# A change to a kernel

A Trainium2 kernel in raw Bass. Each change is traced through the code before it is run; then its result is given, and at the end why.

## The inputs

From the reference program:

~~~python
kernel_name = 'mk_conv_seq_d2_conv_nchw512_r2_78c13a'
~~~

The reference program's inputs, by name, type and shape:

~~~text
x: float32 [2, 256, 32, 32]
L0_conv_bn1_g: float32 [256]
L0_conv_bn1_b: float32 [256]
L0_conv_bn2_g: float32 [256]
L0_conv_bn2_b: float32 [256]
L0_conv_qw: float32 [8, 32, 32]
L0_conv_kw: float32 [8, 32, 32]
L0_conv_vw: float32 [8, 32, 32]
L0_conv_out_w: float32 [256, 256]
L0_conv_out_b: float32 [256]
L0_conv_off_dw_w: float32 [32, 1, 6, 6]
L0_conv_off_dw_b: float32 [32]
L0_conv_off_pw_w: float32 [2, 32]
L0_conv_cpb_w1: float32 [2, 64]
L0_conv_cpb_b1: float32 [64]
L0_conv_cpb_w2: float32 [64, 64]
L0_conv_cpb_b2: float32 [64]
L0_conv_cpb_w3: float32 [64, 1]
L0_conv_cpb_b3: float32 [1]
L0_conv_mlp_w1: float32 [1024, 256]
L0_conv_mlp_b1: float32 [1024]
L0_conv_mlp_w2: float32 [256, 1024]
L0_conv_mlp_b2: float32 [256]
L1_conv_W_qkv: float32 [256, 768]
L1_conv_b_qkv: float32 [768]
L1_conv_W_out: float32 [256, 256]
L1_conv_b_out: float32 [256]
~~~

## The kernel

This version passes the check below. Parts that the changes do not touch are left out, as marked.

~~~python
import concourse.bass as bass
from concourse import mybir
from contextlib import ExitStack
import numpy as np
P = 128
B, C, H, W = 2, 256, 32, 32
N = H * W
CT = C // P
T = B * CT
NH, D = 8, 32
G = B * NH
HP = P // D
KD = 8
J = KD * KD
FT = 4 * C // P
TAPS, STRIDE = 6, 4
PADW, PADR = W + 2, 36
CH = 64
HALF = N // 2
NK = N // P
BN_INV = 1.0 / float(np.sqrt(np.float32(1.0 + 1e-5)))
SCALE = D ** -0.5
CHUNKS, PAIRS = 8, 32
PIECE = 16
AHEADQ, AHEAD1 = 2, 6
HRING, H2RING, BURST, ZRING = 4, 8, 4, 3
PARTS_S = [0, 0, 1, 1, 0, 2]
PARTS_W = [0, 1, 0, 1, 2, 0]
NR = len(PARTS_S)
KROWS = 32 + 16 + NR + 3
Q_STACK, K_STACK = [0, 0, 1], [0, 1, 0]
ROWS = D * len(Q_STACK)
HEADS3, PRING, AHEAD_MAX = 3, 6, 13
QUARTER = N // 4
WS_POOL = 4
SLOTS = G * NK
VEC = {}
# ... lines 38 to 43 left out
NVEC = _at
def build(nc, d, out):
    fp32, bf16, fp16, fp32r = mybir.dt.float32, mybir.dt.bfloat16, mybir.dt.float16, mybir.dt.float32r
    i32 = mybir.dt.int32
    ALU, ACT, AX = mybir.AluOpType, mybir.ActivationFunctionType, mybir.AxisListType
    ctx = ExitStack()
    with ctx:
        def sb(name, shape, dt=fp32):
            return ctx.enter_context(nc.sbuf_tensor(name, shape, dt))
        def sem(name):
            return ctx.enter_context(nc.semaphore(name))
        def dram(name, shape, dt):
            return nc.dram_tensor(name, shape, dt, kind="Internal").ap()
# ... lines 57 to 66 left out
        X = sb("X", [P, T, N])
        XN = sb("XN", [P, T, N])
# ... lines 69 to 76 left out
        wout = late[:, CT * 3 * C:CT * 4 * C].rearrange("p (t n) -> p t n", t=CT)
        bv = sb("bv", [P, NH, D])
        sc = sb("sc", [P, 4])
        pwl = sb("pwl", [P, T, 2, G])
# ... lines 81 to 93 left out
        S = sb("S", [P, G, CHUNKS, W], bf16)
        raw = sb("raw", [P, 2, J // 2 * W])
        U = [late[:, 3 * N + HALF * i:3 * N + HALF * (i + 1)] for i in range(2)]
        V2 = [late[:, 4 * N:4 * N + HALF], sb("V21", [P, HALF])]
        BT = sb("BT", [P, G, HALF])
# ... lines 99 to 121 left out
        ps = ctx.enter_context(nc.psum_tensor("ps", [P, 8 * 512], fp32))
        def bank(i, n=1):
            return ps[:, 512 * i:512 * (i + n)]
        z2 = [bank(2 * i, 2) for i in range(ZRING)]
        V1 = bank(6)
        zb = bank(7)
        def v(name, i=0, n=1):
            a = VEC[name][0] + i
            return vec[:, a:a + n]
        ld_vec, ld_bd, ld_w1, ld_late, ld_w2 = (sem(x) for x in ("ld_vec", "ld_bd", "ld_w1", "ld_late", "ld_w2"))
        ld_x = [sem(f"ld_x{b}") for b in range(B)]
        cleared = sem("cleared")
        dve_chain = sem("dve_chain")
        scales_ready, xn_ready, q_ready, q_saved = (sem(x) for x in ("scales_ready", "xn_ready", "q_ready", "q_saved"))
        xT_ready, xT_saved, conv_ready, gelu_ready = (sem(x) for x in ("xT_ready", "xT_saved", "conv_ready", "gelu_ready"))
        pwl_ready, pw_ready, off_ready, gxy_ready = (sem(x) for x in ("pwl_ready", "pw_ready", "off_ready", "gxy_ready"))
        grid_out, grid_in, w1p_ready, wl1_ready, wl1_saved = (sem(x) for x in ("grid_out", "grid_in", "w1p_ready", "wl1_ready", "wl1_saved"))
        pn_ready, ln_ready, sparts_ready, s_in = (sem(x) for x in ("pn_ready", "ln_ready", "sparts_ready", "s_in"))
        s_out = [sem(f"s_out{a}") for a in range(3)]
        ws_ready, kv_ready, kv_saved, k_ready, v_ready, k_saved, v_saved = (
            sem(x) for x in ("ws_ready", "kv_ready", "kv_saved", "k_ready", "v_ready", "k_saved", "v_saved"))
        abs_ready, hat_ready, ws_pool = sem("abs_ready"), sem("hat_ready"), sem("ws_pool")
        q_copied, qk_ready = sem("q_copied"), sem("qk_ready")
        raw_in, u_ready, v_ready1, z1_added, h1_ready, z2_ready, h2_ready, l3_done = (
            sem(x) for x in ("raw_in", "u_ready", "v_ready1", "z1_added", "h1_ready", "z2_ready", "h2_ready", "l3_done"))
        sf_ready, sf_out, fold_ready, fold_saved, neg_ready = (
            sem(x) for x in ("sf_ready", "sf_out", "fold_ready", "fold_saved", "neg_ready"))
        bias_saved, w3_ready = sem("bias_saved"), sem("w3_ready")
        max_found, max_moved, sum_found, sum_inverted = (sem(x) for x in ("max_found", "max_moved", "sum_found", "sum_inverted"))
        shifted, exped, normed, aT_ready, aT_saved, o_ready, o_saved = (
            sem(x) for x in ("shifted", "exped", "normed", "aT_ready", "aT_saved", "o_ready", "o_saved"))
        y_ready, x1_ready, xn2_ready, hid_ready, hid_saved, m_ready, x2_ready = (
            sem(x) for x in ("y_ready", "x1_ready", "xn2_ready", "hid_ready", "hid_saved", "m_ready", "x2_ready"))
        p_ready, f_hi, f_lo = (sem(x) for x in ("p_ready", "f_hi", "f_lo"))
        parts_out = [sem("parts_out0"), sem("parts_out1")]
        rec_done, qw_scaled, kv_cleared = sem("rec_done"), sem("qw_scaled"), sem("kv_cleared")
        vv_ready, vv_saved = sem("vv_ready"), sem("vv_saved")
        st_in = [sem(f"st_in{i}") for i in range(HEADS3)]
        added, sums_done = sem("added"), sem("sums_done")
        m_hi, m_lo, m_out, m_in, rT_in, ones_ready = sem("m_hi"), sem("m_lo"), sem("m_out"), sem("m_in"), sem("rT_in"), sem("ones_ready")
        sc_ready, mx_ready, st_ready, pr_ready, pv_done, o_done = (
            sem(x) for x in ("sc_ready", "mx_ready", "st_ready", "pr_ready", "pv_done", "o_done"))
        fin_ready, fin_saved, stored = (sem(x) for x in ("fin_ready", "fin_saved", "stored"))
        V = big[:, 0:4, :].rearrange("p a b -> p (a b)").rearrange("p (n j d) -> p n j d", j=NK, n=G)
        rT = XN
        qk3 = sb("qk3", [P, 2, N], fp32r)
        part = [[XN[:, 2 * i + a, :].bitcast(fp32r) for a in range(2)] for i in range(2)]
        QS = [h1h[:, 2 * i:2 * i + 2, :].rearrange("p a b -> p (a b)") for i in range(2)] + [qk3[:, 0, :]]
        KS = [h1l[:, 2 * i:2 * i + 2, :].rearrange("p a b -> p (a b)") for i in range(2)] + [qk3[:, 1, :]]
        PT = [big[:, 4 + i, :] for i in range(PRING)]
        PSUMS = [big[:, 11, :], BT[:, 14:16, :].rearrange("p a b -> p (a b)")]
        OT = [big[:, 10, QUARTER * i:QUARTER * (i + 1)] for i in range(2)]
        orec = [big[:, 10, QUARTER * i:QUARTER * (i + 1)] for i in (2, 3)]
        amax = [sb(f"amax{i}", [P, NK]) for i in range(HEADS3)]
        mparts = [sb(f"mparts{i}", [P, 2, NK], fp32r) for i in range(HEADS3)]
        ones = sb("ones", [P, D])
        out_v = out.rearrange("b (c p) n -> p b c n", p=P)
        x_v = d["x"].rearrange("b (c p) n -> p b c n", p=P)
        block = ctx.enter_context(nc.Block())
        @block.sync
        def _(sp):
            sp.dma_start(vec[:, :], d["vecs"]).then_inc(ld_vec, 16)
            for b in range(B):
                sp.dma_start(X[:, CT * b:CT * (b + 1), :], x_v[:, b]).then_inc(ld_x[b], 16)
            sp.dma_start(ident[:, :], d["ident"]).then_inc(ld_vec, 16)
            sp.dma_start(gridj[:, :], d["gridj"]).then_inc(ld_vec, 16)
            sp.dma_start(gridq[:, :], d["gridq"]).then_inc(ld_vec, 16)
            for h in range(2):
                sp.dma_start(w2[CH * h:CH * (h + 1), :], d["cw2"]).then_inc(ld_w2, 16)
            sp.dma_start(perm[:, :], d["perm"]).then_inc(ld_w2, 16)
            sp.wait_ge(cleared, 3)
            for w, src in ((qw, "qwT"), (kw, "kwT"), (vw, "vwT")):
                for h in range(HP):
                    sp.dma_start(w[D * h:D * (h + 1), :, D * h:D * (h + 1)],
                                 d[src].rearrange("(t h) c o -> h c t o", h=HP)[h]).then_inc(ld_bd, 16)
            sp.wait_ge(gxy_ready, 1)
            sp.dma_start(grid_d, gxy[:, :]).then_inc(grid_out, 16)
            sp.wait_ge(grid_out, 16)
            sp.dma_start(gb[:, :, :].rearrange("p a b -> p (a b)"),
                         grid_d.rearrange("a b -> (a b)").partition_broadcast(P)).then_inc(grid_in, 16)
            sv = s_d.rearrange("a g (m n) -> a m g n", m=8)
            sf = s_f.rearrange("(c g) n -> g c n", c=2)
            def load_raw(g):
                for x in range(2):
                    sp.dma_start(raw[CH * x:CH * (x + 1), :, :], sf[g][:, N * x:N * (x + 1)].partition_broadcast(CH)).then_inc(raw_in, 16)
            def send(a):
                sp.wait_ge(sparts_ready, a + 1)
                sp.dma_start(s_d[a], spt[a][G:2 * G, :]).then_inc(s_out[a], 16)
            def place(r):
                sp.dma_start(S[r:r + 113:16, :, :, :].rearrange("p g a b -> p g (a b)"), sv[PARTS_S[r]]).then_inc(s_in, 16)
# ... lines 212 to 235 left out
                sp.wait_ge(u_ready, 4 * g)
                sp.wait_ge(v_ready1, 2 * g)
                load_raw(g)
            def send_parts(n):
                which, t = n % 2, n // 2
                dst = (q_d, k_d)[which]
                for a, ready in enumerate((f_hi, f_lo)):
                    sp.wait_ge(ready, n + 1)
                    sp.dma_start(dst[a, P * t:P * (t + 1), :], part[which][a].bitcast(fp32)).then_inc(parts_out[which], 16)
            def load_head(n):
                i = n % HEADS3
                for r in range(len(Q_STACK)):
                    sp.dma_start(QS[i][D * r:D * (r + 1), :].bitcast(fp32), q_d[Q_STACK[r], D * n:D * (n + 1), :]).then_inc(st_in[i], 16)
                    sp.dma_start(KS[i][D * r:D * (r + 1), :].bitcast(fp32), k_d[K_STACK[r], D * n:D * (n + 1), :]).then_inc(st_in[i], 16)
            def move_max(n):
                sp.wait_ge(m_lo, n + 1)
                sp.dma_start(m_d[n].rearrange("a (q t) -> q a t", t=NK), mparts[n % HEADS3][:, :, :].bitcast(fp32)).then_inc(m_out, 16)
                sp.wait_ge(m_out, 16 * (n + 1))
                sp.dma_start(QS[n % HEADS3][ROWS:ROWS + 2, :].bitcast(fp32), m_d[n]).then_inc(m_in, 16)
            def place_head(n):
                sp.wait_ge(o_done, n + 1)
                row, t = D * (n % HP), n // HP
                for c in range(4):
                    sp.dma_start(rT[row:row + D, t, QUARTER * c:QUARTER * (c + 1)], OT[n % 2][D * c:D * (c + 1), :]).then_inc(rT_in, 16)
            for n in range(4):
                send_parts(n)
            for i in range(2):
                sp.wait_ge(parts_out[i], 32 * 2)
            for n in range(HEADS3):
                load_head(n)
            for n in range(4, 2 * T):
                send_parts(n)
            for i in range(2):
                sp.wait_ge(parts_out[i], 32 * T)
            move_max(0)
            for n in range(1, G):
                if n + 2 < G:
                    if n >= 2 or n + 2 >= HEADS3:
                        sp.wait_ge(st_ready, NK * (n + 2 - HEADS3 + 1))
                    load_head(n + 2)
                move_max(n)
                place_head(n - 1)
            place_head(G - 1)
            for n in range(T):
                for hf in range(2):
                    sp.wait_ge(fin_saved, 2 * n + hf + 1)
                    sp.dma_start(out_v[:, n // CT, n % CT, HALF * hf:HALF * (hf + 1)],
                                 X[:, n, HALF * hf:HALF * (hf + 1)]).then_inc(stored, 16)
            sp.wait_ge(stored, 16 * 2 * T)
        @block.gpsimd
        def _(pool):
            for m in (qw[:, :, :], kw[:, :, :], vw[:, :, :], qpad[:, :, :], pwl[:, :, :, :]):
                pool.memset(m, 0.0).then_inc(cleared, 1)
            for m in (ks[:, :, :, :], vs[:, :, :, :]):
                pool.memset(m, 0.0).then_inc(kv_cleared, 1)
            pool.wait_ge(ld_vec, 64)
            for i in range(2):
                pool.tensor_copy(S[:, 8 * i:8 * (i + 1), :, :].rearrange("p g a b -> p (g a) b"),
                                 v("one_rows").unsqueeze(2).to_broadcast((P, 8 * CHUNKS, W))).then_inc(cleared, 1)
            pool.wait_ge(q_saved, 2 * T)
            pool.wait_ge(xT_ready, 2 * T)
            for t in range(T):
                row = PADR * t + 1
                pool.tensor_copy(XN[:, t, :].rearrange("p (a b) -> p a b", b=W), qpad[:, row:row + H, 1:1 + W]).then_inc(q_copied, 1)
            for k in range(WS_POOL):
                pool.wait_ge(hat_ready, k + 2)
                pool.tensor_tensor(wsm[:, k, :], wsm[:, k, :], hx[:, :], ALU.mult).then_inc(ws_pool, 1)
            pool.wait_ge(kv_ready, 1)
            for m in range(1, PAIRS * G, 2):
                c, w, hf = m % PAIRS // 4, m % 4 // 2, m % 2
                if m % PIECE == 1:
                    pool.wait_ge(u_ready, 2 * (m // PIECE + 1))
                if m >= HRING:
                    pool.wait_ge(z2_ready, m - HRING + 1)
                if m >= 2:
                    pool.wait_ge(h1_ready, m - 1)
                shape, i = (P, 2, HALF // W, W), m // PIECE % 2
                r5 = "p (w y c q) -> p w y c q"
                u, a = (x[:, :].rearrange(r5, w=2, y=2, c=4)[:, w, :, c % 4, :] for x in (U[i], V2[i]))
                pool.tensor_tensor(h1[m % HRING].rearrange("p (y a b) -> p y a b", y=2, b=W), u.unsqueeze(2).to_broadcast(shape),
                                   a[:, :, HALF // W * hf:HALF // W * (hf + 1)].unsqueeze(3).to_broadcast(shape),
                                   ALU.add).then_inc(z1_added, 1)
            for u in range(G):
                pr = prob[u % 4].rearrange("p (i j) -> p i j", j=J)
                pool.wait_ge(sum_inverted, u + 1)
                pool.tensor_tensor(pr, pr, srec[u % 2][:, :].unsqueeze(2).to_broadcast((P, NK, J)), ALU.mult).then_inc(normed, 1)
            pool.wait_ge(ld_late, 16 * 6)
            pool.tensor_scalar(wqkv[:, :, 0:C], wqkv[:, :, 0:C], SCALE, None, ALU.mult).then_inc(qw_scaled, 1)
            pool.tensor_scalar(v("bq", 0, CT), v("bq", 0, CT), SCALE, None, ALU.mult).then_inc(qw_scaled, 1)
            pool.memset(ones[:, :], 1.0).then_inc(ones_ready, 1)
            pool.wait_ge(ones_ready, 1)
            for i in range(HEADS3):
                pool.tensor_copy(KS[i][ROWS:ROWS + 2, :], ones[ROWS:ROWS + 2, 0:1].to_broadcast((2, N))).then_inc(ones_ready, 1)
            pool.wait_ge(ones_ready, 1 + HEADS3)
            def max_parts(n):
                pool.wait_ge(mx_ready, NK * (n + 1))
                if n >= HEADS3:
                    pool.wait_ge(m_out, 16 * (n - HEADS3 + 1))
                hi, lo = (mparts[n % HEADS3][:, a, :] for a in range(2))
                pool.tensor_copy(hi, amax[n % HEADS3][:, :]).then_inc(m_hi, 1)
                pool.wait_ge(m_hi, n + 1)
                pool.tensor_tensor(lo, amax[n % HEADS3][:, :], hi.bitcast(fp32), ALU.subtract).then_inc(m_lo, 1)
            max_parts(0)
            for j in range(SLOTS // 2):
                if j % 4 == 1 and j // 4 + 1 < G:
                    max_parts(j // 4 + 1)
                pool.wait_ge(pr_ready, 2 * j + 2)
                if j >= 2:
                    pool.wait_ge(sums_done, j - 1)
                pool.tensor_tensor(PSUMS[j % 2], PT[2 * j % PRING], PT[(2 * j + 1) % PRING], ALU.add).then_inc(added, 1)
        @block.scalar
        def _(act):
# ... lines 348 to 365 left out
            for i in range(NK + 1):
                dst, src, pixel = (hx[:, :], gb[:, 0, :], v("px")) if i == 0 else (wsm[:, i - 1, :], gb[:, 1, :], v("py", i - 1))
                act.activation(dst, src, ACT.Abs, scale=-1.0, bias=pixel).then_inc(abs_ready, 1)
                act.wait_ge(abs_ready, i + 1)
                act.activation(dst, dst, ACT.Relu, scale=-1.0, bias=1.0).then_inc(hat_ready, 1)
            def piece(p, d):
                half = HALF // 4 * (p % 2)
                return raw[:, d, :].rearrange("p (k n) -> p k n", k=4)[:, :, half:half + HALF // 4]
            def first_sums(p):
                act.wait_ge(raw_in, 32 * (p // 2 + 1))
                if p >= 2:
                    act.wait_ge(h1_ready, PIECE * (p - 1))
                act.activation(U[p % 2][:, :].rearrange("p (k n) -> p k n", k=4), piece(p, 0), ACT.Identity,
                               scale=v("cw1x")).then_inc(u_ready, 1)
                act.activation(V2[p % 2][:, :].rearrange("p (k n) -> p k n", k=4), piece(p, 1), ACT.Identity,
                               scale=v("cw1y"), bias=v("cb1")).then_inc(u_ready, 1)
            def first_bounds(p):
                if p > 0:
                    act.wait_ge(h1_ready, PIECE * p - 1)
                act.activation(V1.rearrange("p (k n) -> p k n", k=4), piece(p, 1), ACT.Identity, scale=neg[:, 0:1],
                               bias=neg[:, 1:2]).then_inc(v_ready1, 1)
# ... lines 387 to 402 left out
            def relu2(m):
                act.activation(h2[m % H2RING], z2[m % ZRING], ACT.Relu, bias=v("cb2") if m % 2 else 0.0).then_inc(h2_ready, 1)
            for m in range(PAIRS * G):
                act.wait_ge(z2_ready, m + 1)
# ... lines 407 to 414 left out
            for u in range(G + 2):
                if u < G:
                    act.wait_ge(shifted, u + 1)
                    act.activation(prob[u % 4], prob[u % 4], ACT.Exp).then_inc(exped, 1)
                if u >= 2:
                    e = u - 2
                    t, i = e // 4, e % 4
                    act.wait_ge(aT_ready, e + 1)
                    if i == 0 and t >= 2:
                        act.wait_ge(o_ready, t - 1)
                    act.activation(att[t % 2][:, :, :, P * i:P * (i + 1)], bank(2 + e % 2).rearrange("p (h c q) -> p h c q", h=2, c=2),
                                   ACT.Identity).then_inc(aT_saved, 1)
                    if i == 1 and t >= 1:
                        act.wait_ge(o_ready, t)
                        act.activation(ao[:, t - 1, :], bank(4 + 2 * ((t - 1) % 2), 2), ACT.Identity).then_inc(o_saved, 1)
# ... lines 430 to 432 left out
                for ct in range(CT):
                    b, hf = n // 2, n % 2
                    act.wait_ge(x1_ready, CT * n + ct + 1)
                    act.activation(XN[:, CT * b + ct, HALF * hf:HALF * (hf + 1)], X[:, CT * b + ct, HALF * hf:HALF * (hf + 1)],
                                   ACT.Identity, scale=sc[:, CT + ct:CT + ct + 1], bias=v("bn2_b", ct)).then_inc(xn2_ready, 1)
            for n in range(T):
                for f in range(FT):
                    act.wait_ge(hid_ready, FT * n + f + 1)
                    act.activation(hm[:, f, :], bank(f % 4), ACT.Gelu, bias=v("mlp_b1", f)).then_inc(hid_saved, 1)
            act.wait_ge(qw_scaled, 2)
            for n in range(2 * T):
                which, t = n % 2, n // 2
                i = n % 2
                act.wait_ge(p_ready, n + 1)
                if n >= 2:
                    act.wait_ge(f_lo, n - 1)
                    act.wait_ge(parts_out[i], 32 * (n // 2))
                act.activation(part[i][0], bank(2 * i, 2), ACT.Identity, bias=v(("bq", "bk")[which], t % CT)).then_inc(f_hi, 1)
            for s in range(SLOTS):
                act.wait_ge(st_ready, s + 1)
                if s >= PRING:
                    act.wait_ge(pv_done, s - PRING + 1)
                    act.wait_ge(added, (s - PRING) // 2 + 1)
                act.activation(PT[s % PRING], bank(2 + 2 * (s % 2), 2), ACT.Exp).then_inc(pr_ready, 1)
        @block.vector
        def _(dve):
            chain = [0]
            def link(ins):
                chain[0] += 1
                ins.then_inc(dve_chain, 1)
                dve.wait_ge(dve_chain, chain[0])
            dve.wait_ge(ld_vec, 64)
            dve.tensor_scalar(sc[:, 0:CT], v("bn1_g", 0, CT), BN_INV, None, ALU.mult).then_inc(scales_ready, 1)
            dve.tensor_scalar(sc[:, CT:2 * CT], v("bn2_g", 0, CT), BN_INV, None, ALU.mult)
            dve.tensor_scalar(neg[:, :], v("cw1y", 0, 2), -1.0, None, ALU.mult).then_inc(neg_ready, 1)
            dve.wait_ge(fold_ready, 1)
            dve.tensor_copy(w1s[:, :], bank(7)[0:2, 0:CH]).then_inc(fold_saved, 1)
            dve.wait_ge(fold_saved, 1)
            link(dve.tensor_copy(w1p[:, 0, :], w1s[:, :]))
            link(dve.tensor_tensor(w1r[:, :], w1s[:, :], w1p[:, 0, :], ALU.subtract))
            link(dve.tensor_copy(w1p[:, 1, :], w1r[:, :]))
            link(dve.tensor_tensor(w1p[:, 2, :], w1r[:, :], w1p[:, 1, :], ALU.subtract))
            dve.tensor_copy(w1f[:, :, :], w1p[:, :, :]).then_inc(w1p_ready, 1)
            dve.wait_ge(cleared, 5)
            for h in range(HP):
                for t in range(T):
                    last = dve.tensor_copy(pwl[D * h:D * (h + 1), t, :, HP * t + h], vec[D * h:D * (h + 1), VEC["pw"][0]:VEC["pw"][0] + 2])
            last.then_inc(pwl_ready, 1)
            for r in range(2 * T):
                t, hf = r // 2, r % 2
                dve.wait_ge(q_ready, r + 1)
                row = PADR * t + 1 + (H // 2) * hf
                dve.tensor_copy(qpad[:, row:row + H // 2, 1:1 + W], bank(r).rearrange("p (a b) -> p a b", b=W)).then_inc(q_saved, 1)
            dve.wait_ge(q_saved, 2 * T)
            for tap in range(TAPS * TAPS):
                ky, kx = tap // TAPS, tap % TAPS
                src = qpad[:, ky:ky + STRIDE * (T * 9 - 1) + 1:STRIDE, kx:kx + STRIDE * (KD - 1) + 1:STRIDE]
                if tap == 0:
                    link(dve.tensor_scalar(conv[:, :, :], src, v("dw_w", 0), None, ALU.mult))
                else:
                    link(dve.scalar_tensor_tensor(conv[:, :, :], src, v("dw_w", tap), conv[:, :, :], ALU.mult, ALU.add))
            dve.sem_inc(conv_ready, 1)
# ... lines 495 to 502 left out
            link(dve.tensor_tensor(pos.rearrange(r3, j=J), gridq[:, :].unsqueeze(1).to_broadcast(shape),
                                   npos[:, :].unsqueeze(2).to_broadcast(shape), ALU.subtract))
            dve.tensor_scalar(pp, pos, 0.0, None, ALU.max).then_inc(pn_ready, 1)
            dve.tensor_scalar(pn, pos, -1.0, 0.0, ALU.mult, ALU.max).then_inc(pn_ready, 1)
            link(dve.memset(w3s[:, :], 0.0))
            for h in range(2):
# ... lines 509 to 526 left out
            def bound1(m):
                c, w, hf = m % PAIRS // 4, m % 4 // 2, m % 2
                shape = (P, 2, HALF // W, W)
                r5 = "p (w y c q) -> p w y c q"
                u, b = (x.rearrange(r5, w=2, y=2, c=4)[:, w, :, c % 4, :] for x in (U[m // PIECE % 2][:, :], V1))
                dve.tensor_tensor(h1[m % HRING].rearrange("p (y a b) -> p y a b", y=2, b=W), u.unsqueeze(2).to_broadcast(shape),
                                  b[:, :, HALF // W * hf:HALF // W * (hf + 1)].unsqueeze(3).to_broadcast(shape), ALU.max).then_inc(h1_ready, 1)
            def relu1(m):
                dve.wait_ge(z1_added, m // 2 + 1)
                dve.tensor_scalar(h1[m % HRING], h1[m % HRING], 0.0, None, ALU.max).then_inc(h1_ready, 1)
            dve.sem_inc(bias_saved, 1)
            dve.wait_ge(kv_ready, 1)
            for m in range(PAIRS * G + AHEAD1):
                if m < PAIRS * G:
# ... lines 541 to 543 left out
                    if m % 2 == 1:
                        relu1(m)
                    else:
                        if m >= HRING:
                            dve.wait_ge(z2_ready, m - HRING + 1)
                        bound1(m)
                g = (m - AHEAD1 + 1) // PAIRS - 1
                if g >= 0 and (m - AHEAD1 + 1) % PAIRS == 0:
                    dve.wait_ge(l3_done, PAIRS // BURST * (g + 1))
                    dve.tensor_copy(BT[:, g, :], zb).then_inc(bias_saved, 1)
            dve.wait_ge(bias_saved, G + 1)
            shape = (P, NK, J)
            for u in range(G + 1):
                if u < G:
                    sim = bank(u % 2).rearrange("p (i j) -> p i j", j=J)
                    dve.wait_ge(qk_ready, u + 1)
                    dve.tensor_reduce(smax[u % 2][:, :], sim, AX.X, ALU.max).then_inc(max_found, 1)
                if u >= 1:
                    pr = prob[(u - 1) % 4].rearrange("p (i j) -> p i j", j=J)
                    dve.wait_ge(exped, u)
                    dve.tensor_reduce(ssum[(u - 1) % 2][:, :], pr, AX.X, ALU.add).then_inc(sum_found, 1)
                if u < G:
                    dve.wait_ge(max_found, u + 1)
# ... lines 567 to 580 left out
                for ct in range(CT):
                    r = CT * n + ct
                    xs = X[:, CT * b + ct, HALF * hf:HALF * (hf + 1)]
                    dve.wait_ge(y_ready, r + 1)
                    dve.scalar_tensor_tensor(xs, bank(r % 4), v("out_b", ct), xs, ALU.add, ALU.add).then_inc(x1_ready, 1)
            for n in range(T):
                b, hf = n // 2, n % 2
                for ct in range(CT):
                    r = CT * n + ct
                    xs = X[:, CT * b + ct, HALF * hf:HALF * (hf + 1)]
                    dve.wait_ge(m_ready, r + 1)
                    dve.wait_ge(xn2_ready, r + 1)
                    dve.scalar_tensor_tensor(xs, bank(4 + r % 4), v("mlp_b2", ct), xs, ALU.add, ALU.add).then_inc(x2_ready, 1)
            def value(n):
                b, jt = n // NK, n % NK
                dve.wait_ge(vv_ready, n + 1)
                dve.tensor_tensor(V[:, NH * b:NH * (b + 1), jt, :], bank(4 + n % 4)[:, 0:C].rearrange("p (n d) -> p n d", d=D),
                                  bv[:, :, :], ALU.add).then_inc(vv_saved, 1)
            def maxes(x):
                n, it = x // NK, x % NK
                dve.wait_ge(sc_ready, x + 1)
                if it == 0 and n >= HEADS3:
                    dve.wait_ge(m_lo, n - HEADS3 + 1)
                dve.tensor_reduce(amax[n % HEADS3][:, it:it + 1], bank(0, 2), AX.X, ALU.max, negate=True).then_inc(mx_ready, 1)
            def divide(n):
                dve.wait_ge(pv_done, NK * (n + 1))
                dve.wait_ge(sums_done, NK // 2 * (n + 1))
                dve.reciprocal(orec[n % 2], bank(6 + n % 2)[:, QUARTER:2 * QUARTER]).then_inc(rec_done, 1)
                dve.wait_ge(rec_done, n + 1)
                if n >= 2:
                    dve.wait_ge(rT_in, 64 * (n - 1))
                dve.tensor_tensor(OT[n % 2], bank(6 + n % 2)[:, 0:QUARTER], orec[n % 2], ALU.mult).then_inc(o_done, 1)
            dve.wait_ge(qw_scaled, 2)
            for n in range(2 * T):
                which, t = n % 2, n // 2
                i = n % 2
                dve.wait_ge(f_hi, n + 1)
                dve.scalar_tensor_tensor(part[i][1], bank(2 * i, 2), v(("bq", "bk")[which], t % CT), part[i][0].bitcast(fp32),
                                         ALU.add, ALU.subtract).then_inc(f_lo, 1)
            for x in range(NK):
                value(2 * x)
                value(2 * x + 1)
                maxes(x)
            for x in range(NK, SLOTS + 2 * NK + 1):
                if x < SLOTS:
                    maxes(x)
                n = (x - NK - AHEAD_MAX - 3) // NK
                if n >= 0 and (x - NK - AHEAD_MAX - 3) % NK == 0:
                    divide(n)
            for n in range(2 * T):
                b, ct, hf = n // 4, n // 2 % 2, n % 2
                xs = X[:, CT * b + ct, HALF * hf:HALF * (hf + 1)]
                dve.wait_ge(fin_ready, n + 1)
                dve.scalar_tensor_tensor(xs, bank(n % 4), v("b_out", ct), xs, ALU.add, ALU.add).then_inc(fin_saved, 1)
        @block.tensor
        def _(pe):
            pe.wait_ge(ld_vec, 64)
            pe.wait_ge(ld_w2, 16 * 3)
            pe.matmul(bank(7)[0:2, 0:CH], v("cw1y", 0, 2)[0:CH, :], w2[0:CH, :], start=True, stop=False)
            pe.matmul(bank(7)[0:2, 0:CH], v("zero", 0, 2)[0:CH, :], ident[0:CH, 0:CH], start=False, stop=True).then_inc(fold_ready, 1)
            pe.wait_ge(ld_bd, 16 * 3 * HP)
            for t in range(T):
# ... lines 643 to 645 left out
                for hf in range(2):
                    pe.matmul(bank(2 * t + hf), qw[:, t % CT, :], XN[:, t, HALF * hf:HALF * (hf + 1)],
                              start=True, stop=True).then_inc(q_ready, 1)
            pe.wait_ge(ld_vec, 64)
            for r in range(2 * T):
# ... lines 651 to 671 left out
            for k in range(NK):
                if k < WS_POOL:
                    pe.wait_ge(ws_pool, k + 1)
                else:
                    pe.wait_ge(ws_ready, k + 1 - WS_POOL)
                for t in range(T):
                    for h in range(HP):
                        g = HP * t + h
                        last = pe.matmul(ps[D * h:D * (h + 1), 512 + J * t:512 + J * (t + 1)],
                                         xnT[:, t, P * k + D * h:P * k + D * (h + 1)], wsm[:, k, J * g:J * (g + 1)],
                                         start=(k == 0 and t == 0), stop=(k == NK - 1), skip_group_check=True)
            last.then_inc(kv_ready, 1)
            pe.wait_ge(kv_saved, 1)
            for t in range(T):
                last = pe.matmul(bank(2)[:, J * t:J * (t + 1)], kw[:, t % CT, :], kvs[:, t, :], start=True, stop=True)
            last.then_inc(k_ready, 1)
            for t in range(T):
                for i in range(2):
                    last = pe.matmul(bank(3)[J * i:J * (i + 1), P * t:P * (t + 1)], kvs[:, t, :], vw[:, t % CT, :],
                                     start=True, stop=True)
            last.then_inc(v_ready, 1)
            def offset(m):
                g, c, w, hf = m // PAIRS, m % PAIRS // 4, m % 4 // 2, m % 2
                rows = HALF // W
                for y in range(2):
                    for x in range(2):
                        pe.matmul(z2[m % ZRING][CH * y:CH * (y + 1), HALF * x:HALF * (x + 1)],
                                  wl1[CH * x:CH * x + KROWS, 2 * w + y, :],
                                  S[CH * x:CH * x + KROWS, g, c, rows * hf:rows * (hf + 1)].unsqueeze(2).to_broadcast((KROWS, rows, W)),
                                  start=True, stop=False, skip_group_check=True)
            def layer2(m):
                for y in range(2):
                    for x in range(2):
                        last = pe.matmul(z2[m % ZRING][CH * y:CH * (y + 1), HALF * x:HALF * (x + 1)], w2[CH * x:CH * (x + 1), :],
                                         h1[m % HRING][CH * x:CH * (x + 1), HALF * y:HALF * (y + 1)],
                                         start=(m % 2 == 1), stop=True, skip_group_check=True)
                last.then_inc(z2_ready, 1)
            def layer3(m):
                a = 31 - 2 * (m % PAIRS // 2)
                for k in range(4):
                    last = pe.matmul(zb[32 * k:32 * (k + 1), :], w3s[:, a:a + 32],
                                     h2[(m + k // 2) % H2RING][:, HALF * (k % 2):HALF * (k % 2 + 1)],
                                     start=(m % PAIRS == 0), stop=(m % PAIRS == PAIRS - 2))
                return last
            pe.wait_ge(w3_ready, 1)
            pe.wait_ge(wl1_saved, 1)
# ... lines 718 to 720 left out
            for m in range(PAIRS * G + AHEADQ):
# ... lines 722 to 728 left out
                n = m - AHEADQ + 1
                if n > 0 and n % BURST == 0:
                    if n % PAIRS == BURST:
                        pe.wait_ge(bias_saved, n // PAIRS + 1)
# ... lines 733 to 736 left out
            def sims(u):
                t, i = u // 4, u % 4
                if u >= 2:
                    pe.wait_ge(shifted, u - 1)
                sim = bank(u % 2).rearrange("p (f h j) -> p f h j", f=2, h=HP)
                for h in range(HP):
                    pe.matmul(sim[:, :, h, :], BT[:, HP * t + h, P * i:P * (i + 1)], perm[:, :],
                              start=(h == 0), stop=False, skip_group_check=True)
                for hf in range(2):
                    last = pe.matmul(bank(u % 2)[:, 256 * hf:256 * (hf + 1)], XN[:, t, P * (4 * hf + i):P * (4 * hf + i + 1)],
                                     ks[:, t, :, :].rearrange("p h j -> p (h j)"), start=False, stop=True, skip_group_check=True)
                last.then_inc(qk_ready, 1)
            def values(t):
                pe.wait_ge(aT_saved, 4 * (t + 1))
                if t >= 2:
                    pe.wait_ge(o_saved, t - 1)
                for hf in range(2):
                    for c in range(2):
                        a = 512 * (4 + 2 * (t % 2) + hf)
                        last = pe.matmul(ps[2 * D * c:2 * D * (c + 1), a:a + HALF], vs[:, t, c, :], att[t % 2][:, hf, c, :],
                                         start=True, stop=True)
                last.then_inc(o_ready, 1)
            pe.wait_ge(h2_ready, PAIRS * G)
# ... lines 760 to 765 left out
            for u in range(G):
                if u + 2 < G:
                    sims(u + 2)
                if u % 4 == 0 and u > 0:
                    values(u // 4 - 1)
                pe.wait_ge(normed, u + 1)
# ... lines 772 to 779 left out
            for n in range(T):
                b, hf = n // 2, n % 2
                for ct in range(CT):
                    r = CT * n + ct
                    if r >= 4:
                        pe.wait_ge(x1_ready, r - 3)
                    for kt in range(CT):
                        last = pe.matmul(bank(r % 4), outw[:, kt, P * ct:P * (ct + 1)], ao[:, CT * b + kt, HALF * hf:HALF * (hf + 1)],
                                         start=(kt == 0), stop=(kt == CT - 1))
                    last.then_inc(y_ready, 1)
            pe.wait_ge(x1_ready, 2 * T)
            for n in range(T):
                b, hf = n // 2, n % 2
                pe.wait_ge(xn2_ready, CT * (n + 1))
                for f in range(FT):
                    r = FT * n + f
                    if r >= 4:
                        pe.wait_ge(hid_saved, r - 3)
                    for kt in range(CT):
                        last = pe.matmul(bank(f % 4), m1[:, kt, P * f:P * (f + 1)], XN[:, CT * b + kt, HALF * hf:HALF * (hf + 1)],
                                         start=(kt == 0), stop=(kt == CT - 1))
                    last.then_inc(hid_ready, 1)
                for ct in range(CT):
# ... lines 803 to 813 left out
            pe.wait_ge(qw_scaled, 2)
            for n in range(2 * T):
                which, t = n % 2, n // 2
                b, mt = t // CT, t % CT
                if n >= 2:
                    pe.wait_ge(f_lo, n - 1)
                for hf in range(2):
                    for kt in range(CT):
                        last = pe.matmul(bank(2 * (n % 2) + hf), wv[:, kt, which, P * mt:P * (mt + 1)],
                                         X[:, CT * b + kt, HALF * hf:HALF * (hf + 1)], start=(kt == 0), stop=(kt == CT - 1))
                last.then_inc(p_ready, 1)
            def value(n):
                b, jt = n // NK, n % NK
                if n >= 4:
                    pe.wait_ge(vv_saved, n - 3)
                for kt in range(CT):
                    last = pe.matmul(bank(4 + n % 4)[:, 0:C], X[:, CT * b + kt, P * jt:P * (jt + 1)], wv[:, kt, 2, :],
                                     start=(kt == 0), stop=(kt == CT - 1))
                last.then_inc(vv_ready, 1)
            def along(x):
                n, it = x // NK, x % NK
                if it == 0:
                    pe.wait_ge(st_in[n % HEADS3], 96 * (n // HEADS3 + 1))
                if x >= 1:
                    pe.wait_ge(mx_ready, x)
                for hf in range(2):
                    last = pe.matmul(bank(hf), QS[n % HEADS3][0:ROWS, it:it + NK * (P - 1) + 1:NK],
                                     KS[n % HEADS3][0:ROWS, HALF * hf:HALF * (hf + 1)], start=True, stop=True)
                last.then_inc(sc_ready, 1)
            def across(s):
                n, kt = s // NK, s % NK
                if kt == 0:
                    pe.wait_ge(m_in, 16 * (n + 1))
                if s >= 2:
                    pe.wait_ge(pr_ready, s - 1)
                for hf in range(2):
                    last = pe.matmul(bank(2 + 2 * (s % 2) + hf), KS[n % HEADS3][0:ROWS + 2, P * kt:P * (kt + 1)],
                                     QS[n % HEADS3][0:ROWS + 2, HALF * hf:HALF * (hf + 1)], start=True, stop=True)
                last.then_inc(st_ready, 1)
            def weigh(s):
                n, kt = s // NK, s % NK
                if kt == 0 and n >= 2:
                    pe.wait_ge(o_done, n - 1)
                pe.wait_ge(pr_ready, s + 1)
                for c in range(4):
                    last = pe.matmul(bank(6 + n % 2)[D * c:D * (c + 1), 0:QUARTER], V[:, n, kt, :],
                                     PT[s % PRING][:, QUARTER * c:QUARTER * (c + 1)],
                                     start=(kt == 0), stop=(kt == NK - 1), skip_group_check=True)
                last.then_inc(pv_done, 1)
            def sums(j):
                n = j // (NK // 2)
                pe.wait_ge(added, j + 1)
                for c in range(4):
                    last = pe.matmul(bank(6 + n % 2)[D * c:D * (c + 1), QUARTER:2 * QUARTER], ones[:, :],
                                     PSUMS[j % 2][:, QUARTER * c:QUARTER * (c + 1)],
                                     start=False, stop=(j % (NK // 2) == NK // 2 - 1), skip_group_check=True)
                last.then_inc(sums_done, 1)
            pe.wait_ge(f_lo, 2 * T)
            for x in range(NK):
                value(2 * x)
                value(2 * x + 1)
                along(x)
            for x in range(NK, AHEAD_MAX):
                along(x)
            pe.wait_ge(vv_saved, 2 * NK)
            pe.wait_ge(ones_ready, 1 + HEADS3)
            for s in range(SLOTS + 4):
                if s < SLOTS:
                    across(s)
                if s + AHEAD_MAX < SLOTS:
                    along(s + AHEAD_MAX)
                if s % 2 == 1:
                    if 0 <= s - 3 < SLOTS:
                        weigh(s - 3)
                        weigh(s - 2)
                    if s >= 5:
                        sums((s - 5) // 2)
            pe.wait_ge(mx_ready, SLOTS)
            pe.wait_ge(pr_ready, SLOTS)
            for n in range(2 * T):
                b, ct, hf = n // 4, n // 2 % 2, n % 2
                if n % 4 == 0:
                    pe.wait_ge(rT_in, 64 * NH * (b + 1))
                if n >= 4:
                    pe.wait_ge(fin_saved, n - 3)
                for kt in range(CT):
                    last = pe.matmul(bank(n % 4), wout[:, kt, P * ct:P * (ct + 1)], rT[:, CT * b + kt, HALF * hf:HALF * (hf + 1)],
                                     start=(kt == 0), stop=(kt == CT - 1))
                last.then_inc(fin_ready, 1)
def kernel(**inputs):
    import numpy as _np
    import concourse.bacc as _bacc
    from concourse import mybir as _mybir
    from concourse.bass_utils import run_bass_kernel_spmd as _run
    a = {k: _np.asarray(v) for k, v in inputs.items()}
    L0, L1 = "L0_conv_", "L1_conv_"
    def col(x):
        return x.reshape(-1, P).T
    def rep(x, n):
        return _np.tile(x, (n, 1))
    bqkv = a[L1 + "b_qkv"].reshape(NH, 3, D)
    part = _np.arange(P)
    vecs = _np.concatenate([
        col(a[L0 + "bn1_g"]), col(a[L0 + "bn1_b"]), col(a[L0 + "bn2_g"]), col(a[L0 + "bn2_b"]), col(a[L0 + "out_b"]),
        col(a[L0 + "mlp_b2"]), col(a[L1 + "b_out"]), col(a[L0 + "mlp_b1"]),
        rep(a[L0 + "off_dw_w"].reshape(D, TAPS * TAPS), HP), rep(a[L0 + "off_dw_b"].reshape(D, 1), HP),
# ... lines 920 to 932 left out
    perm = _np.zeros((P, P), _np.float32)
    for row in range(P):
        k, c, w, y = row // 32, row % 32 // 4, row % 4 // 2, row % 2
        perm[row, J * (k // 2) + 8 * (4 * (k % 2) + 2 * w + y) + c] = 1.0
    j = _np.arange(J)
    gq = (2.0 * _np.arange(W, dtype=_np.float32) / _np.float32(W - 1) - 1.0).astype(_np.float32)
    arrays = {
        "x": a["x"].reshape(B, C, N), "vecs": vecs, "ident": _np.eye(P, dtype=_np.float32),
        "gridj": _np.concatenate([_np.tile(j % KD, (G, 1)), _np.tile(j // KD, (G, 1))]).astype(_np.float32),
        "gridq": _np.tile(gq, (2 * G, 1)),
# ... lines 943 to 945 left out
        "out_wT": a[L0 + "out_w"].T, "m1T": a[L0 + "mlp_w1"].T, "m2T": a[L0 + "mlp_w2"].T,
        "wqkv": a[L1 + "W_qkv"].reshape(C, NH, 3, D).transpose(0, 2, 1, 3).reshape(C, 3 * C), "wout": a[L1 + "W_out"], "bv": bqkv[:, 2],
    }
    arrays = {k: _np.ascontiguousarray(v) for k, v in arrays.items()}
    nc = _bacc.Bacc("TRN2", target_bir_lowering=False, num_devices=1)
    d = {k: nc.dram_tensor("in_" + k, v.shape, _mybir.dt.from_np(v.dtype), kind="ExternalInput").ap() for k, v in arrays.items()}
    out = nc.dram_tensor("out", (B, C, N), _mybir.dt.float32, kind="ExternalOutput").ap()
    build(nc, d, out)
    r = _run(nc, [{"in_" + k: v for k, v in arrays.items()}], core_ids=[0])
    return _np.asarray(r.results[0]["out"]).reshape(B, C, H, W)
~~~

## The check

Each version is built for the chip and then run in the instruction-level simulator with its race detector on. The run must end, and the outputs must be finite and agree with the reference within bounds. A version can fail by a data race, a semaphore race, a deadlock, NaN or inf, wrong values, a read of memory that it has not written, or a refusal by the build. The simulator fills memory that was never written with NaN and refuses most reads of bytes that still belong to an earlier tile. The race detector takes semaphore waits and drains, with what follows from them, as order. Queue order serves between TensorE's matmuls and transposes, except in the row-tile case below; on another engine it does not order a compute instruction's write after an earlier compute instruction's read, whatever the distance. It also counts as data races, when nothing orders them, two engines on one PSUM bank and 32-partition quadrant, reads included; two matmuls from different row tiles of one tiling mode into one bank and quadrant; and two Pool instructions in which different Q7 cores both read or both write the same 16 partitions, the cores being counted from each operand's start partition. A wait on an engine's compute instruction covers its earlier compute instructions. Most reads of SBUF or PSUM bytes last written under another tensor's name are refused, padding included.

## Change 1, to the kernel above

~~~diff
--- before.py
+++ after.py
@@ -177,6 +177,10 @@
         ones = sb("ones", [P, D])
         out_v = out.rearrange("b (c p) n -> p b c n", p=P)
         x_v = d["x"].rearrange("b (c p) n -> p b c n", p=P)
+        def along_banks(x):
+            return 2 * (x % 2 if x < AHEAD_MAX else 2 * (x - AHEAD_MAX) % 3)
+        def across_banks(s):
+            return 2 * ((2 * s + 1) % 3)
         block = ctx.enter_context(nc.Block())
         @block.sync
         def _(sp):
@@ -267,14 +271,14 @@
                 send_parts(n)
             for i in range(2):
                 sp.wait_ge(parts_out[i], 32 * T)
-            move_max(0)
-            for n in range(1, G):
-                if n + 2 < G:
-                    if n >= 2 or n + 2 >= HEADS3:
-                        sp.wait_ge(st_ready, NK * (n + 2 - HEADS3 + 1))
+            for n in range(G):
+                move_max(n)
+                if n >= 2:
+                    place_head(n - 2)
+                if HEADS3 <= n + 2 < G:
+                    sp.wait_ge(st_ready, NK * (n + 2 - HEADS3 + 1))
                     load_head(n + 2)
-                move_max(n)
-                place_head(n - 1)
+            place_head(G - 2)
             place_head(G - 1)
             for n in range(T):
                 for hf in range(2):
@@ -453,7 +457,7 @@
                 if s >= PRING:
                     act.wait_ge(pv_done, s - PRING + 1)
                     act.wait_ge(added, (s - PRING) // 2 + 1)
-                act.activation(PT[s % PRING], bank(2 + 2 * (s % 2), 2), ACT.Exp).then_inc(pr_ready, 1)
+                act.activation(PT[s % PRING], bank(across_banks(s), 2), ACT.Exp).then_inc(pr_ready, 1)
         @block.vector
         def _(dve):
             chain = [0]
@@ -601,7 +605,7 @@
                 dve.wait_ge(sc_ready, x + 1)
                 if it == 0 and n >= HEADS3:
                     dve.wait_ge(m_lo, n - HEADS3 + 1)
-                dve.tensor_reduce(amax[n % HEADS3][:, it:it + 1], bank(0, 2), AX.X, ALU.max, negate=True).then_inc(mx_ready, 1)
+                dve.tensor_reduce(amax[n % HEADS3][:, it:it + 1], bank(along_banks(x), 2), AX.X, ALU.max, negate=True).then_inc(mx_ready, 1)
             def divide(n):
                 dve.wait_ge(pv_done, NK * (n + 1))
                 dve.wait_ge(sums_done, NK // 2 * (n + 1))
@@ -834,20 +838,24 @@
                 n, it = x // NK, x % NK
                 if it == 0:
                     pe.wait_ge(st_in[n % HEADS3], 96 * (n // HEADS3 + 1))
-                if x >= 1:
-                    pe.wait_ge(mx_ready, x)
+                if AHEAD_MAX + 2 <= x:
+                    pe.wait_ge(pr_ready, x - AHEAD_MAX - 1)
+                elif x >= 2:
+                    pe.wait_ge(mx_ready, x - 1 + (x == AHEAD_MAX))
                 for hf in range(2):
-                    last = pe.matmul(bank(hf), QS[n % HEADS3][0:ROWS, it:it + NK * (P - 1) + 1:NK],
+                    last = pe.matmul(bank(along_banks(x) + hf), QS[n % HEADS3][0:ROWS, it:it + NK * (P - 1) + 1:NK],
                                      KS[n % HEADS3][0:ROWS, HALF * hf:HALF * (hf + 1)], start=True, stop=True)
                 last.then_inc(sc_ready, 1)
             def across(s):
                 n, kt = s // NK, s % NK
                 if kt == 0:
                     pe.wait_ge(m_in, 16 * (n + 1))
-                if s >= 2:
-                    pe.wait_ge(pr_ready, s - 1)
+                if s - 1 + AHEAD_MAX < SLOTS:
+                    pe.wait_ge(mx_ready, AHEAD_MAX + s - 1 + (s > 0))
+                else:
+                    pe.wait_ge(pr_ready, s - 2)
                 for hf in range(2):
-                    last = pe.matmul(bank(2 + 2 * (s % 2) + hf), KS[n % HEADS3][0:ROWS + 2, P * kt:P * (kt + 1)],
+                    last = pe.matmul(bank(across_banks(s) + hf), KS[n % HEADS3][0:ROWS + 2, P * kt:P * (kt + 1)],
                                      QS[n % HEADS3][0:ROWS + 2, HALF * hf:HALF * (hf + 1)], start=True, stop=True)
                 last.then_inc(st_ready, 1)
             def weigh(s):
@@ -878,16 +886,14 @@
             pe.wait_ge(vv_saved, 2 * NK)
             pe.wait_ge(ones_ready, 1 + HEADS3)
             for s in range(SLOTS + 4):
+                if s + AHEAD_MAX < SLOTS:
+                    along(s + AHEAD_MAX)
                 if s < SLOTS:
                     across(s)
-                if s + AHEAD_MAX < SLOTS:
-                    along(s + AHEAD_MAX)
-                if s % 2 == 1:
-                    if 0 <= s - 3 < SLOTS:
-                        weigh(s - 3)
-                        weigh(s - 2)
-                    if s >= 5:
-                        sums((s - 5) // 2)
+                if 0 <= s - 2 < SLOTS:
+                    weigh(s - 2)
+                if s % 2 == 1 and s >= 5:
+                    sums((s - 5) // 2)
             pe.wait_ge(mx_ready, SLOTS)
             pe.wait_ge(pr_ready, SLOTS)
             for n in range(2 * T):
~~~

### Trace

1. Hunks in order.
 - New helpers `along_banks(x)` and `across_banks(s)` return a first PSUM bank out of 0, 2 and 4.
 - The sync loop now runs `move_max(n)`, `place_head(n - 2)`, the `st_ready` wait and `load_head(n + 2)`, with heads 14 and 15 placed afterwards. It touches QS, KS, OT, rT, `m_in`, `st_in` and `rT_in`.
 - The Exp activation and the max reduction take their banks from the helpers.
 - `along` drops its `mx_ready, x` wait for three cases. `across` swaps `pr_ready, s - 1` for `mx_ready` or `pr_ready, s - 2`.
 - The PE loop issues `along` before `across`, `weigh(s - 2)` on every trip, and sums on odd trips as before.

2. Constants: G = 16, NK = 8, SLOTS = 128, AHEAD_MAX = 13, PRING = 6, HEADS3 = 3, ROWS = 96. Precedence makes the helper `2 * ((2*(x-13)) % 3)`. So `along(13+s)` has ring index 2s and `across(s)` has 2s+1, modulo 3.
 - s=0: along(13) on banks 0-1, across(0) on 2-3.
 - s=1: along(14) on 4-5, across(1) on 0-1.
 - s=2: along(15) on 2-3, across(2) on 4-5.
 Bank 5 is the highest, clear of the 6 and 7 used by `weigh`.

3. Does `along` overwrite a bank still being read? For x = 2..12 the last user is along(x-2), which needs mx_ready x-1, and the wait is exactly that. x=13 on banks 0-1 follows along(12), which needs 13; `x - 1 + (x == AHEAD_MAX)` gives 13. x=14 on banks 4-5 follows only the value banks, and `pe.wait_ge(vv_saved, 2 * NK)` stands before the loop. x=15 (s=2) follows across(0), which needs pr_ready 1; 15-13-1 = 1. x=64 (s=51) follows across(49), which needs 50; the wait is 50. x=127 (s=114) needs 113 and waits for 113. Closed.

4. Does `across`? s=0 on 2-3 follows along(11), which needs mx_ready 12; `13 + 0 - 1 + 0` = 12. s=1 on 0-1 follows along(13), which needs 14; the wait is 14. s=50 follows along(62), which needs 63, and 63 is waited for. s=115 follows along(127); the wait is 128. At s=116 along(128) does not exist, so the last user is across(113), which needs pr_ready 114; `s - 2` is 114. s=127 waits for 125, which is Exp of across(124), again three back. Closed.

5. First use of the new early banks: along(1) writes 2-3 in the prelude. The projections used 0-3, read by ACT (`f_hi`) and then DVE (`f_lo`). `pe.wait_ge(f_lo, 2 * T)` precedes, and each f_lo instruction waited for its f_hi. Afterwards the final matmuls use 0-3 behind `mx_ready, SLOTS` and `pr_ready, SLOTS`. The last Exp reads banks 0-1 (255 % 3 = 0), which is covered.

6. Do two engines share a bank? ACT waits for st_ready s+1 and DVE for sc_ready x+1. Each reads its own ring slot, and reuse goes through steps 3 and 4. Operands keep legal forms: at most 512 fp32 columns per matmul, and PSUM reads from ACT and DVE. No conflict.

7. `weigh` and `sums` on banks 6/7: weigh(8n) at trip 8n+2 opens the bank with start. The first sums of that head, sums(4n), comes at trip 8n+5, so its start=False finds the bits cleared by this head. The last sums of the head before, sums(4n-1), comes at 8n+3 on the other bank. weigh(8n) waits for o_done n-1, the divide of the bank's last user. weigh(127) runs at trip 129 and sums(63) at 131, the last trip of range(132). Each weigh waits for its pr_ready, and Exp keeps its `pv_done` and `added` waits for the PT ring.

8. QS/KS reuse: load_head(3) at n=1 waits for st_ready 8. That covers across(7) and the earlier along(7) on PE, since PE completes matmuls in order. At n=13, load_head(15) waits for 96, which ends head 11; that is head 12's start, and slot 15%3 = 0 last held head 12. Check again: `NK * (13 + 2 - 3 + 1)` = 104, which ends head 12. The first figure was wrong and the line is right. move_max(n) writes rows 96-97 of a slot whose old head was covered by the load_head(n) wait, two trips earlier.

9. Is there a cycle? along(8n) at trip 8n-13 needs load_head(n), which needs st_ready 8n-16, move_max(n-2) (mx_ready 8n-8) and place_head(n-4). All come from earlier trips. across(8n) needs move_max(n), behind place_head(n-3), whose divide sits after maxes(8n) and needs sums(4n-9), at trip 8n-13. In that trip across(8n-13) waits for mx_ready 8n, which maxes(8n-1) gives before the divide. divide(m) must pass before maxes(8m+25), first demanded by across(8m+13); its sums(4m+3) is at trip 8m+11. Its rT_in needs place_head(m-2), on sync trip m after move_max(m), which needs mx_ready 8m+8. Pool's max_parts(h) blocks at j = 4h-3 until along(8h+7) at trip 8h-6, when PE has demanded only sums(4h-6). No cycle found.

10. `m_in`: can head n+1's increment meet across(8n)'s wait? move_max(n+1) needs mx_ready 8n+16, so along(8n+15), trip 8n+2, after across(8n). Ordered. For st_in, load_head(n+3) comes only after st_ready 8(n+1), after along(8n)'s wait.

11. `rT_in`: divide(n) waits for 64(n-1) while place_head(n-1) may be issued. Before, a move_max with its `m_out` wait stood between heads 13 and 14. Now place_head(13), (14) and (15) follow each other, and divide(15) waits for 896. Head 14's increments could help reach it while head 13 still reads OT[1], if completions were unordered: the Trainium skill on DMA says completion is not FIFO per issuing engine, so on the chip this is a hazard. But `m_out` was never a wait on rT_in. It orders head 13 only if a later DMA's completion on the queue covers earlier ones, and by that same rule head 14's increments cover head 13. Without that rule the passing version already has the overlap at every middle head. This remains the main doubt.

12. No fault follows from the ring, the bits or the waits. The riskiest new access is across(1) onto banks 0-1 after along(13), closed by `pe.wait_ge(mx_ready, AHEAD_MAX + s - 1 + (s > 0))`. The residual risk is the `rT_in` tail, as a semaphore race. The forecast is a pass.

Verdict before the run: it passes the check (chance of passing: 76 in 100).

### Result

The version failed with a semaphore race.

~~~text
SemaphoreRace: DVE (I-6008) waits for semaphore $197 rT_in >= 896, which can be met by SP (I-445) (incremented it to 848), SP (I-446) (incremented it to 864), SP (I-447) (incremented it to 880), SP (I-448) (incremented it to 896) and also by SP (I-450) (incremented it to 912), SP (I-451) (incremented it to 928), SP (I-452) (incremented it to 944), SP (I-453) (incremented it to 960): on hardware the wait may pass after either.
~~~

## Trying a fix

Step 11 found it: the wait for 896 is `divide(15)`'s; 848 to 896 belong to `place_head(13)` and 912 to 960 to `place_head(14)`, now issued without a DMA-completion wait between. Sync must see 896 before head 14's increments; earlier heads keep an `m_out` wait between them.

~~~diff
--- before.py
+++ after.py
@@ -279,4 +279,5 @@
                     sp.wait_ge(st_ready, NK * (n + 2 - HEADS3 + 1))
                     load_head(n + 2)
+            sp.wait_ge(rT_in, 64 * (G - 2))
             place_head(G - 2)
             place_head(G - 1)
~~~

The new wait puts head 14's increments after the ones that `divide(15)` counts, and head 15's come after that divide's `o_done`. It cannot deadlock: 64 * 14 = 896 is supplied by heads 0 to 13, all issued before it, and nothing those transfers need follows it. Banks, slots and counts stay as they were. The remaining risk is another fault in the ring or head order that the stopped run hid, which the recount does not show. Chance of passing: 90 in 100.

The patched version passed the check.

The pass confirms that ordering head 14's copies after head 13's completion cures the race; the patched version was not run on a chip. It gives up the overlap of those two heads' copies. "Sync must see 896 before head 14's increments" claims too much: one semaphore per half of `OT` would also separate the counts. The printed lines show no other place to mend, since `move_max` stands between the earlier pairs.

## Why change 1 failed

An increment that a wait did not count is safe when it is ordered after the wait or after the increments counted. The `o_done` wait of `place_head(14)` gives neither: it follows `divide(14)`, whose own wait counted heads 0 to 12 only, so it says nothing of head 13's copies. Before the change, `move_max(15)` with its `m_out` wait stood here. The Trainium skill on DMA gives the hazard: two transfers in flight on one semaphore can pass a wait early, so a chip could overwrite `OT[1]` while it is read.

The trace in hindsight. Step 11 had the place, the heads and the number, then closed it wrongly: "by that same rule head 14's increments cover head 13". Coverage is per SDMA engine. The full count of a separate semaphore, `m_out`, collects every engine's strongly ordered increment, each behind that engine's earlier writes. A mixed total on `rT_in` does not: fast engines can supply increments of head 14 while a slow engine still owes head 13's.

So its other claim, that without the rule the passing version has the overlap at every middle head, posed a false choice. In the original kernel a `move_max` stands between each two heads up to 14, and its `sp.wait_ge(m_out, 16 * (n + 1))` likely gave the checker its order. On the chip that also holds if the `m_out` copy uses all 16 engines, as its 128-row side suggests. The changed loop keeps that wait between heads up to 13 and loses it in the tail. The patched version puts a direct wait on `rT_in` there.

The ring counts of steps 3 and 4 hold on recount.

To carry over. When a loop over DMAs that share a counting semaphore is reordered, take each wait on that semaphore, the tail included, and find what orders the increments it does not count: either they come after the wait itself, as head 15's do through `o_done`, or they come after all the increments it counts, for instance through a completion wait on the issuing engine. A total that increments of a later group can help to reach does not prove that the earlier group is done.
